# A change to a kernel

A Trainium2 kernel in raw Bass. Each change is traced through the code before it is run; then its result is given, and at the end why.

## The inputs

From the reference program:

~~~python
kernel_name = 'mk_conv_preact_d2_conv_nhwc256_r4_dc814e'
~~~

The reference program's inputs, by name, type and shape:

~~~text
x: float32 [32, 32, 32, 64]
L0_conv_q: float32 [2, 16]
L0_conv_Wk: float32 [64, 32]
L0_conv_Wv: float32 [64, 32]
L0_conv_Wmlp: float32 [32, 4]
L0_conv_alpha: float32 []
L0_conv_We: float32 [4, 3, 3, 64, 64]
L0_conv_be: float32 [4, 64]
L1_conv_t_in_w: float32 [256, 64]
L1_conv_t_conv_w: float32 [128, 4]
L1_conv_t_conv_b: float32 [128]
L1_conv_t_xproj_w: float32 [36, 128]
L1_conv_t_dt_w: float32 [128, 4]
L1_conv_t_dt_b: float32 [128]
L1_conv_t_A_log: float32 [128, 16]
L1_conv_t_D: float32 [128]
L1_conv_t_out_w: float32 [64, 128]
L1_conv_d_in_w: float32 [256, 64]
L1_conv_d_conv_w: float32 [128, 4]
L1_conv_d_conv_b: float32 [128]
L1_conv_d_xproj_w: float32 [36, 128]
L1_conv_d_dt_w: float32 [128, 4]
L1_conv_d_dt_b: float32 [128]
L1_conv_d_A_log: float32 [128, 16]
L1_conv_d_D: float32 [128]
L1_conv_d_out_w: float32 [64, 128]
~~~

## The kernel

This version passes the check below. Parts that the changes do not touch are left out, as marked.

~~~python
from contextlib import ExitStack
import concourse.bass as bass
from concourse import mybir
IMAGES, SIDE, CH = 32, 32, 64
HEADS, DIM_HEAD, EXPERTS, STEPS = 2, 16, 4, 3
PIX = SIDE * SIDE // 2
ROWS2 = SIDE // 2
INNER, STATES, TAPS = 128, 16, 4
SEQS = PIX // SIDE
UNITS = IMAGES * 4
MAIN, ANTI = 3 * 128, 4 * 64
MIX = MAIN + ANTI
PHASES = 2 * STEPS
PAD = TAPS - 1
WIDE = SIDE + PAD
def build(nc, x_in, wk, q, wvT, wmlp, alpha, we, be, mamba_w, out, mid_x, mid_n):
# ... lines 17 to 22 left out
    def sem(name):
        return ctx.enter_context(nc.semaphore(name))
    with ctx:
# ... lines 26 to 58 left out
        two = range(2)
        early = dict(
# ... lines 61 to 64 left out
            dt=[sb(f"dt{b}", [128, SEQS, SIDE]) for b in two],
# ... lines 66 to 90 left out
        for out_par, straight, crossed in ((0, high, low), (1, low, high)):
            expert_loads += [(anti_of(straight, out_par, 0), tap_of(straight, 1)), (anti_of(straight, out_par, 1), tap_of(straight, 2)),
                             (anti_of(crossed, out_par, 0), tap_of(straight, 0))]
# ... lines 94 to 102 left out
        norm_rows = nc.dram_tensor("norm_rows", (IMAGES, 128, ROWS2 * WIDE), f32, kind="Internal").ap()
# ... lines 104 to 201 left out
        def _(dve):
# ... lines 203 to 226 left out
            for par in range(2):
                rows = slice(64 * par, 64 * par + 64)
                for n in range(HEADS):
                    at = 8 * par + 4 * n
# ... lines 231 to 234 left out
            for par in range(2):
                rows = slice(64 * par, 64 * par + 64)
                for n in range(HEADS):
                    at = 64 + 8 * par + 4 * n
# ... lines 239 to 290 left out
def stage1(nc, ctx, memory, x_in, mid_x, norm_rows, c):
# ... lines 292 to 300 left out
    def sem(name):
        return ctx.enter_context(nc.semaphore(name))
    team, two = range(TEAM), range(2)
    fresh = [[sb(f"fresh_{g}{a}", [128, PIX]) for a in team] for g in two]
    xc, padded, shifted, w_mixed, x1, xn = [], [], [], [], [], []
    for g in two:
        xc.append([sb(f"xc_{g}{a}", [128, PIX]) for a in team])
        padded.append([sb(f"pad_{g}{a}", [128, ROWS2, SIDE + 2]) for a in team])
        w_mixed.append([sb(f"wm_{g}{a}", [128, MIX]) for a in team])
        if g == 0:
            mix0 = [sb(f"mix0_{b}", [128, MIX]) for b in two]
            scrap = sb("scrap", [R, PIX])
            mod_w = sb("mod_w", [R, 128])
            sb("spare", [128, 1760])
            shf_00 = sb("shf_00", [128, ROWS2, SIDE + 2])
            map_all = sb("map_all", [128, TEAM, PIX])
            attn_map = sb("attn_map", [128, PIX])
            attn, map_rows = attn_map[0:R, :], attn_map[R:R + 2 * TEAM, :]
    for par in two:
        shifted.append([shf_00 if a == par == 0 else sb(f"shf_{par}{a}", [128, ROWS2, SIDE + 2]) for a in team])
    for g in two:
        x1.append([sb(f"x1_{g}{a}", [128, PIX]) for a in team])
        xn.append([sb(f"xn_{g}{a}", [128, ROWS2, WIDE]) for a in team])
    map_scratch = nc.dram_tensor("map_scratch", (2 * TEAM, PIX), f32, kind="Internal").ap()
    stats = sb("stats", [128, TEAM, 6])
    moments = sb("moments", [128, TEAM, 2])
    gn = sb("gn", [128, 14, TEAM])
    hold = sb("hold", [128, 1])
    top = sb("top", [128, 1])
    neg_top = sb("neg_top", [R, 1])
    parts = sb("parts", [128, 2])
    r = sb("r", [R, 1])
    kmap = sb("kmap", [R, 1])
    ratio = sb("ratio", [R, 1])
    ratios = sb("ratios", [R, TEAM * EXPERTS])
    logit = sb("logit", [128, TEAM, EXPERTS])
    prob = sb("prob", [128, TEAM, EXPERTS])
    col = sb("col", [128, 6, TEAM])
    above = sb("above", [128, TEAM, EXPERTS, EXPERTS])
    equal = sb("equal", [128, TEAM, EXPERTS, EXPERTS])
    rank = sb("rank", [128, TEAM, EXPERTS])
    chosen = sb("chosen", [128, TEAM, EXPERTS])
    wsel = sb("wsel", [128, TEAM, EXPERTS])
    bias_e = sb("bias_e", [128, TEAM, EXPERTS])
    bias = [sb(f"bias_{g}", [128, TEAM]) for g in two]
    allowed = [sb(f"allowed_{g}", [128, TEAM, EXPERTS]) for g in two]
    penalty = [sb(f"penalty_{g}", [128, TEAM, EXPERTS]) for g in two]
    p_route = memory.enter_context(nc.psum_tensor("p_route", [128, 512], f32))
    p_conv = [memory.enter_context(nc.psum_tensor(f"p_conv{a}", [128, 512], f32)) for a in team]
    p_modul = memory.enter_context(nc.psum_tensor("p_modul", [128, 512], f32))
    p_small = memory.enter_context(nc.psum_tensor("p_small", [128, 512], f32))
    p_gn = memory.enter_context(nc.psum_tensor("p_gn", [128, 512], f32))
    P_SWAP, P_SUM, P_LOGIT = slice(0, 1), slice(8, 10), slice(16, 16 + TEAM * EXPERTS)
    P_MEAN, P_VAR = slice(0, TEAM), slice(16, 16 + TEAM)
    fresh_in = [sem(f"s1_fresh{g}") for g in two]
    x_loaded = [sem(f"s1_x_loaded{g}") for g in two]
    stored = [sem(f"s1_stored{g}") for g in two]
    gn_mean_in = sem("s1_gn_mean_in")
    gn_mean = sem("s1_gn_mean")
    gn_var_in = sem("s1_gn_var_in")
    gn_var = sem("s1_gn_var")
    gn_v = sem("s1_gn_v")
    gn_ln = sem("s1_gn_ln")
    gn_rs = sem("s1_gn_rs")
    gn_scale = sem("s1_gn_scale")
    x_norm = sem("s1_x_norm")
    x_out = sem("s1_x_out")
    x_step = sem("s1_x_step")
    x1_ready = sem("s1_x1_ready")
    score_done = sem("s1_score_done")
    top_ready = sem("s1_top_ready")
    swap_done = sem("s1_swap_done")
    neg_top_ready = sem("s1_neg_top_ready")
    exp_done = sem("s1_exp_done")
    parts_ready = sem("s1_parts_ready")
    sum_done = sem("s1_sum_done")
    ratios_ready = sem("s1_ratios_ready")
    logit_done = sem("s1_logit_done")
    mod_w_ready = sem("s1_mod_w_ready")
    modul_done = sem("s1_modul_done")
    map_ready = sem("s1_map_ready")
    map_stored = sem("s1_map_stored")
    map_loaded = sem("s1_map_loaded")
    wexp_in = sem("s1_wexp_in")
    wexp_done = sem("s1_wexp_done")
    wsel_ready = sem("s1_wsel_ready")
    scaled = sem("s1_scaled")
    mix_ready = sem("s1_mix_ready")
# ... lines 389 to 394 stand in the diff
    link = sem("s1_link")
    route = c["route"][:].rearrange("p a m -> p (a m)")
    def ge(eng, s, value):
        if value > 0:
            eng.wait_ge(s, value)
    def each_phase(eng, slot):
        for i in range(BODIES):
            for k in range(PHASES):
                slot(i, k, i > 0 or k == PHASES - 1, i < BODIES - 1 or k < PHASES - 1)
    def norm_made(i, k, before):
        if k in (3, 4) and i < BODIES - 1:
            return (4 * i + k - 1, "in", k - 3)
        if k == 0 and not before:
            return (1, "in", 1)
        if k in (1, 2) and before:
            return (4 * i - 1 + k, "out", k - 1)
        return None
    def norm_applied(i, k, before, after):
        if k == PHASES - 1:
            return (4 * i + 2, "in", 0) if after else None
        if k == 0:
            return (4 * i - 1 if before else 1, "in", 1)
        if k in (1, 2) and before:
            return (4 * i - 1 + k, "out", k - 1)
        return None
    def norm_place(kind, pair):
        return (10 + 2 * pair, 11 + 2 * pair) if kind == "in" else (9, 7)
    def conv_taken(eng, i, k, a):
        if k < PHASES - 2:
            ge(eng, x_step, 16 * i + (4 * k + a + 1))
        else:
            ge(eng, x1_ready, 8 * i + (4 * (k - PHASES + 2) + a + 1))
    def fetch_fresh(sp, body, g):
        for a in team:
            sp.dma_start(fresh[g][a][:], x_in[2 * TEAM * body + TEAM * g + a]).then_inc(fresh_in[g], 16)
    def fetch_first(sp):
        for g in two:
            fetch_fresh(sp, 0, g)
    def store_x(sp, g, body=BODIES - 1):
        sp.wait_ge(x1_ready, 8 * body + 4 * g + 4)
        for a in team:
            sp.dma_start(mid_x[2 * TEAM * body + TEAM * g + a], x1[g][a][:]).then_inc(stored[g], 16)
    def store_norm(sp, g, body=BODIES - 1):
        sp.wait_ge(x_out, 2 * body + g + 1)
        for a in team:
            sp.dma_start(norm_rows[2 * TEAM * body + TEAM * g + a],
                         xn[g][a][:].rearrange("p j w -> p (j w)")).then_inc(stored[g], 16)
    def sync_program(sp):
        def fetch(body, g):
            for a in team:
                sp.dma_start(x1[g][a][:], x_in[2 * TEAM * body + TEAM * g + a]).then_inc(x_loaded[g], 16)
        def spread_map(P):
            sp.wait_ge(map_ready, P + 1)
            sp.dma_start(map_scratch[:], map_rows[:]).then_inc(map_stored, 16)
            ge(sp, padded_ready, 4 * P)
            sp.wait_ge(map_stored, 16 * P + 16)
            for h in two:
                rows = map_scratch[TEAM * h:TEAM * h + TEAM].rearrange("a n -> (a n)")
                sp.dma_start(map_all[CH * h:CH * h + CH, :, :].rearrange("p a n -> p (a n)"),
                             rows.partition_broadcast(CH)).then_inc(map_loaded, 16)
        def slot(i, k, before, after):
            spread_map(i * PHASES + k)
            if k in (0, 1) and after and i < BODIES - 1:
                sp.wait_ge(x_norm, 2 * i + k + 1)
                fetch_fresh(sp, i + 1, k)
            if k in (2, 3) and i:
                store_x(sp, k - 2, i - 1)
                store_norm(sp, k - 2, i - 1)
                sp.wait_ge(stored[k - 2], 32 * TEAM * i)
                fetch(i, k - 2)
        for g in two:
            fetch(0, g)
        each_phase(sp, slot)
    def group_mean(pe, n):
        pe.wait_ge(gn_mean_in, n + 1)
        nc.tensor.matmul(p_gn[:, P_MEAN], c["group_mean"][:], moments[:, :, 0],
                         start=True, stop=True).then_inc(gn_mean, 1)
    def group_var(pe, n):
        pe.wait_ge(gn_var_in, n + 1)
        nc.tensor.matmul(p_gn[:, P_VAR], c["group_mean"][:], gn[:, 2, :],
                         start=True, stop=True).then_inc(gn_var, 1)
    def conv_main(pe, i, k, a):
        g, P = k % 2, i * PHASES + k
        bank = p_conv[a]
        pe.wait_ge(w_ready, 4 * P + a + 1)
        pe.wait_ge(padded_ready, 4 * P + a + 1)
        if k:
            conv_taken(pe, i, k - 1, a)
        elif i:
            conv_taken(pe, i - 1, PHASES - 1, a)
        elif a == 0:
            pe.wait_ge(c["mamba_ready"], 1)
        for dx in range(3):
            for par in two:
                nc.tensor.matmul(bank[CH * par:CH * par + CH, :],
                                 w_mixed[g][a][:, 128 * dx + CH * par:128 * dx + CH * par + CH],
                                 padded[g][a][:, :, dx:dx + SIDE], start=(dx == 0), stop=False)
    def conv_anti(pe, i, k, a):
# ... lines 493 to 498 stand in the diff
                mm = nc.tensor.matmul(bank[CH * par:CH * par + CH, :], w_mixed[g][a][:, at:at + CH],
                                      shifted[par][a][:, :, 1 + n:1 + n + SIDE], start=False, stop=(n == 1))
        mm.then_inc(conv_done, 1)
    def last_conv(pe, a):
        conv_main(pe, BODIES - 1, PHASES - 1, a)
        if a == 2:
            group_mean(pe, 4 * BODIES - 2)
        conv_anti(pe, BODIES - 1, PHASES - 1, a)
        if a == 2:
            group_var(pe, 4 * BODIES - 2)
    def last_norm(pe):
        group_mean(pe, 4 * BODIES - 1)
        group_var(pe, 4 * BODIES - 1)
    def tensor_program(pe, prepare):
        def score(i, k, a):
            g, t = k % 2, k // 2
            P = i * PHASES + k
            if a == 0:
                ge(pe, parts_ready, P)
            if t == 0:
                pe.wait_ge(x_norm, 2 * i + g + 1)
            else:
                pe.wait_ge(x_step, 16 * i + (4 * (k - 2) + a + 1))
            for part in two:
                at = R * part + R // 2 * (a // 2)
                mm = nc.tensor.matmul(p_route[at:at + R // 2, :], route[:, 128 * a + at:128 * a + at + R // 2],
                                      xc[g][a][:], start=(a % 2 == 0), stop=(a % 2 == 1))
            if a == TEAM - 1:
                mm.then_inc(score_done, 1)
        def swap(P):
            pe.wait_ge(top_ready, P + 1)
            nc.tensor.matmul(p_small[:, P_SWAP], c["neg_swap"][:], top[:], start=True, stop=True).then_inc(swap_done, 1)
        def total(P):
            pe.wait_ge(parts_ready, P + 1)
            nc.tensor.matmul(p_small[:, P_SUM], c["both_par"][:], parts[:], start=True, stop=True).then_inc(sum_done, 1)
        def logits(P):
            pe.wait_ge(ratios_ready, P + 1)
            nc.tensor.matmul(p_small[:, P_LOGIT], c["ones"][0:R, :], ratios[:], start=True, stop=True).then_inc(logit_done, 1)
        def modulation(P):
            pe.wait_ge(mod_w_ready, P + 1)
            ge(pe, map_ready, P)
            nc.tensor.matmul(p_modul[:], mod_w[:], attn[:], start=True, stop=True).then_inc(modul_done, 1)
        def slot(i, k, before, after):
            norm = norm_made(i, k, before)
            P = i * PHASES + k
            last = (i, k - 1) if k else (i - 1, PHASES - 1)
            runs_conv = k > 0 or before
            if runs_conv:
                conv_main(pe, *last, 0)
            score(i, k, TEAM - 1)
            if runs_conv:
                conv_anti(pe, *last, 0)
            swap(P)
            if norm:
                group_mean(pe, norm[0])
            if runs_conv:
                conv_main(pe, *last, 1)
            else:
                prepare(pe, 0)
            total(P)
            if norm:
                group_var(pe, norm[0])
            if runs_conv:
                conv_anti(pe, *last, 1)
            else:
                prepare(pe, 1)
            logits(P)
            modulation(P)
            if runs_conv:
                for a in (2, 3):
                    conv_main(pe, *last, a)
                    conv_anti(pe, *last, a)
            else:
                prepare(pe, 2)
            if after:
                for a in range(TEAM - 1):
                    score(*((i, k + 1) if k < PHASES - 1 else (i + 1, 0)), a)
        pe.wait_ge(c["const_built"], 4)
        group_mean(pe, 0)
        group_var(pe, 0)
        pe.wait_ge(c["route_ready"], 1)
        for a in range(TEAM - 1):
            score(0, 0, a)
        pe.wait_ge(c["const_built"], 10)
        pe.wait_ge(zeroed, ZEROS)
        pe.wait_ge(zeroed_dve, ZEROS_DVE)
        each_phase(pe, slot)
    def group_root(act, n):
        act.wait_ge(gn_v, n + 1)
        nc.scalar.activation(gn[:, 4, :], gn[:, 3, :], ACT.Ln).then_inc(gn_ln, 1)
        act.wait_ge(gn_ln, n + 1)
        nc.scalar.activation(gn[:, 5, :], gn[:, 4, :], ACT.Exp, scale=-0.5).then_inc(gn_rs, 1)
    def norm_apply(act, n, kind, pair):
        act.wait_ge(gn_scale, n + 1)
        scale, shifted_by = norm_place(kind, pair)
        for a in team:
            src, dst = ((fresh[pair][a][:], xc[pair][a][:]) if kind == "in" else
                        (x1[pair][a][:].rearrange("p (j w) -> p j w", w=SIDE), xn[pair][a][:, :, PAD:]))
            o = nc.scalar.activation(dst, src, ACT.Identity, scale=gn[:, scale, a:a + 1], bias=gn[:, shifted_by, a:a + 1])
        o.then_inc(x_norm if kind == "in" else x_out, 1)
    def shift(act, P, g, a):
        ge(act, conv_done, 4 * (P - 1) + a + 1)
        act.wait_ge(padded_ready, 4 * P + a + 1)
# ... lines 602 to 609 stand in the diff
            shift(act, BODIES * PHASES - 1, 1, a)
    def last_root(act, g):
        group_root(act, 4 * BODIES - 2 + g)
    def last_apply(act, g):
        norm_apply(act, 4 * BODIES - 2 + g, "out", g)
    def scalar_program(act, prepare):
        def step_out(i, k, a):
            g = k % 2
            act.wait_ge(conv_done, 4 * (i * PHASES + k) + a + 1)
            nc.scalar.activation(xc[g][a][:], p_conv[a][:], ACT.Identity,
                                 bias=bias[g][:, a:a + 1]).then_inc(x_step, 1)
        def scale_experts(P, a):
            ge(act, w_ready, 4 * P + a - 1)
            b = a % 2
            nc.scalar.mul(mix0[b][:], c["we"][:, 0, :], wsel[:, a, 0:1]).then_inc(scaled, 1)
        def slot(i, k, before, after):
            P, g = i * PHASES + k, k % 2
            made, applied = norm_made(i, k, before), norm_applied(i, k, before, after)
            steps = 1 <= k <= PHASES - 2
            act.wait_ge(neg_top_ready, P + 1)
            ge(act, modul_done, P)
            nc.scalar.activation(attn[:], p_route[0:R, :], ACT.Exp, bias=neg_top[:],
                                 accum_out=parts[0:R, 1:2]).then_inc(exp_done, 1)
            if steps:
                step_out(i, k - 1, 0)
            if P:
                shift(act, P - 1, 1 - g, 2)
                shift(act, P - 1, 1 - g, 3)
            if made:
                group_root(act, made[0])
            act.wait_ge(wexp_in, P + 1)
            nc.scalar.activation(prob[:], logit[:], ACT.Exp, scale=1.0 / 1.5).then_inc(wexp_done, 1)
            if steps:
                step_out(i, k - 1, 1)
            act.wait_ge(modul_done, P + 1)
            ge(act, map_stored, 16 * P)
            nc.scalar.activation(map_rows[:], p_modul[0:2 * TEAM, :], ACT.Identity, bias=1.0).then_inc(map_ready, 1)
            if P == 0:
                prepare(act)
                act.wait_ge(*c["experts_loaded"])
            act.wait_ge(wsel_ready, P + 1)
            scale_experts(P, 0)
            scale_experts(P, 1)
            if applied:
                norm_apply(act, *applied)
            if steps:
                step_out(i, k - 1, 2)
            scale_experts(P, 2)
            scale_experts(P, 3)
            if steps:
                step_out(i, k - 1, 3)
            shift(act, P, g, 0)
            shift(act, P, g, 1)
        group_root(act, 0)
        norm_apply(act, 0, "in", 0)
        act.wait_ge(zeroed, ZEROS)
        each_phase(act, slot)
    def gpsimd_program(pool):
        for g in two:
            for a in team:
# ... lines 670 to 684 stand in the diff
        n_links[0] += 1
        ins.then_inc(link, 1)
        dve.wait_ge(link, n_links[0])
    def norm_moments(dve, src):
        for a in team:
            st = nc.vector.bn_stats(stats[:, a, :], src[a][:])
        chain(dve, st)
        nc.vector.memset(hold[:], 0.0)
        for a in team:
            ag = nc.vector.bn_aggr(moments[:, a, :], stats[:, a, :])
        ag.then_inc(gn_mean_in, 1)
    def norm_variance_in(dve, n, free=None):
        dve.wait_ge(gn_mean, n + 1)
        if free:
            ge(dve, *free)
        chain(dve, nc.vector.tensor_copy(gn[:, 0, :], p_gn[:, P_MEAN]))
        chain(dve, nc.vector.tensor_tensor(gn[:, 1, :], moments[:, :, 0], gn[:, 0, :], ALU.subtract))
        chain(dve, nc.vector.tensor_tensor(gn[:, 2, :], gn[:, 1, :], gn[:, 1, :], ALU.mult))
        nc.vector.tensor_tensor(gn[:, 2, :], gn[:, 2, :], moments[:, :, 1], ALU.add).then_inc(gn_var_in, 1)
    def norm_variance(dve, n):
        dve.wait_ge(gn_var, n + 1)
        nc.vector.tensor_scalar(gn[:, 3, :], p_gn[:, P_VAR], 1e-5, None, ALU.add).then_inc(gn_v, 1)
    def norm_scale(dve, n, kind="out", pair=0):
        scale, shifted_by = norm_place(kind, pair)
        dve.wait_ge(gn_rs, n + 1)
        for src_r, dst_r in ((5, 8), (8, scale)):
            chain(dve, nc.vector.tensor_tensor(gn[:, 6, :], gn[:, src_r, :], gn[:, src_r, :], ALU.mult))
            chain(dve, nc.vector.tensor_tensor(gn[:, 6, :], gn[:, 6, :], gn[:, 3, :], ALU.mult))
            chain(dve, nc.vector.tensor_scalar(gn[:, 6, :], gn[:, 6, :], -0.5, 1.5, ALU.mult, ALU.add))
            chain(dve, nc.vector.tensor_tensor(gn[:, dst_r, :], gn[:, 6, :], gn[:, src_r, :], ALU.mult))
        nc.vector.scalar_tensor_tensor(gn[:, shifted_by, :], gn[:, 0, :], -1.0, gn[:, scale, :],
                                       ALU.mult, ALU.mult).then_inc(gn_scale, 1)
    def step_last(dve, i, g, some):
        k = 2 * (STEPS - 1) + g
        dve.wait_ge(x_loaded[g], 16 * TEAM * i + 16 * TEAM)
        for a in some:
            dve.wait_ge(conv_done, 4 * (i * PHASES + k) + a + 1)
            nc.vector.scalar_tensor_tensor(x1[g][a][:], p_conv[a][:], bias[g][:, a:a + 1], x1[g][a][:],
                                           ALU.add, ALU.add).then_inc(x1_ready, 1)
    def x1_complete(dve, i, g):
        dve.wait_ge(x1_ready, 8 * i + 4 * g + 4)
    def mix_first(dve, P, g, a):
        dve.wait_ge(scaled, 4 * P + a + 1)
        nc.vector.scalar_tensor_tensor(mix0[a % 2][:], c["we"][:, 1, :], wsel[:, a, 1:2], mix0[a % 2][:],
                                       ALU.mult, ALU.add).then_inc(mix_ready, 1)
    def mix_second(dve, P, g, a):
        dve.wait_ge(mix_ready, 8 * P + (1, 2, 5, 6)[a])
        nc.vector.scalar_tensor_tensor(mix0[a % 2][:], c["we"][:, 2, :], wsel[:, a, 2:3], mix0[a % 2][:],
                                       ALU.mult, ALU.add).then_inc(mix_ready, 1)
    def mix_last(dve, P, g, a):
        dve.wait_ge(mix_ready, 8 * P + (3, 4, 7, 8)[a])
        ge(dve, conv_done, 4 * (P - 2) + a + 1)
        nc.vector.scalar_tensor_tensor(w_mixed[g][a][:], c["we"][:, 3, :],
                                       wsel[:, a, 3:4], mix0[a % 2][:], ALU.mult, ALU.add).then_inc(w_ready, 1)
    def norm_first(dve):
        nc.vector.memset(top[64:128, :], 0.0).then_inc(zeroed_dve, 1)
        nc.vector.memset(parts[64:128, :], 0.0).then_inc(zeroed_dve, 1)
        dve.wait_ge(fresh_in[0], 16 * TEAM)
        norm_moments(dve, fresh[0])
        norm_variance_in(dve, 0)
        norm_variance(dve, 0)
        norm_scale(dve, 0, "in", 0)
        for a in team:
            nc.vector.memset(shifted[0][a][:, 0, :], 0.0).then_inc(zeroed_dve, 1)
            nc.vector.memset(shifted[1][a][:, ROWS2 - 1, :], 0.0).then_inc(zeroed_dve, 1)
    def last_vector(dve, part):
        last, n = (BODIES - 1, 1), 4 * BODIES - 1
        if part == 0:
            norm_moments(dve, x1[0])
            norm_variance_in(dve, n - 1, (x_out, 2 * BODIES - 2))
            norm_variance(dve, n - 1)
            norm_scale(dve, n - 1)
            step_last(dve, *last, (2, 3))
            x1_complete(dve, *last)
            norm_moments(dve, x1[1])
        elif part == 1:
            norm_variance_in(dve, n, (x_out, 2 * BODIES - 1))
        elif part == 2:
            norm_variance(dve, n)
        else:
            norm_scale(dve, n)
    def vector_program(dve, prepare):
        def slot(i, k, before, after):
# ... lines 768 to 825 left out
            ge(dve, modul_done, P)
# ... lines 827 to 852 left out
            ge(dve, w_ready, 4 * P)
# ... lines 854 to 877 left out
    return dict(
# ... lines 879 to 882 left out
        p_conv=p_conv, x_norm=x_norm, conv_done=conv_done, w_ready=w_ready, padded_ready=padded_ready,
        map_ready=map_ready, map_stored=map_stored, exp_done=exp_done, parts_ready=parts_ready,
        modul_done=modul_done, x1_ready=x1_ready, stored=stored, gn_v=gn_v)
def stage2(nc, ctx, memory, mid_x, norm_rows, out, c, early, s1):
# ... lines 887 to 891 left out
    HALF = SIDE // 2
# ... lines 893 to 911 left out
    def sem(name):
        return ctx.enter_context(nc.semaphore(name))
    two, four = range(2), range(4)
# ... lines 915 to 923 left out
    rows_out = sb("rows_out", [128, SIDE, ROWS2])
    gated = [sb(f"gated{b}", [128, PIX]) for b in two]
    cols_in = sb("cols_in", [128, SIDE, ROWS2 + 2])
    resid = sb("resid", [128, PIX])
    result = sb("result", [128, ROWS2, SIDE])
# ... lines 929 to 938 left out
    conv_done = sem("conv_done")
# ... lines 940 to 946 left out
    dt_ready = sem("dt_ready")
    dtx_ready = sem("dtx_ready")
    skip_added = sem("skip_added")
    padded = sem("padded")
# ... lines 951 to 967 left out
    def ge(eng, s, value):
        if value > 0:
            eng.wait_ge(s, value)
# ... lines 971 to 998 left out
    def spread_chunk(sp, u, k):
        ge(sp, read_done, PAIRS * u + k + 1 - PAIRS)
# ... lines 1001 to 1003 left out
    def spread_first(sp):
# ... lines 1005 to 1007 left out
        sp.wait_ge(s1["conv_done"], 92)
# ... lines 1009 to 1014 left out
    def fetch_norm(sp, image, before):
        for h in two:
            ge(sp, z_done, before + h)
# ... lines 1018 to 1058 left out
    def project_conv(pe, u, unit):
# ... lines 1060 to 1064 left out
        ge(pe, left, u - 2)
        ge(pe, rows_copied, u)
        if m == ROWS:
            for pair in two:
                mm = nc.tensor.matmul(p_a[:], w_rows[:, pair, :],
                                      rows_of(half)[:, :, PAD - 2 * pair:PAD - 2 * pair + SIDE],
                                      start=(pair == 0), stop=(pair == 1))
        else:
            for p, terms in ((0, ((0, 0), (1, 1), (2, 2))), (1, ((3, 0), (4, 1)))):
                for n, shift in terms:
                    mm = nc.tensor.matmul(p_a[:, 256 * p:256 * p + 256], w_cols[:, n, :],
                                          cols_in[:, HALF * half:HALF * half + HALF, 2 - shift:2 - shift + ROWS2],
                                          start=(shift == 0), stop=((n, shift) == terms[-1]))
        mm.then_inc(conv_done, 1)
    def project_z(pe, u, unit):
        m, half, _ = unit
        ge(pe, dt_ready, u)
# ... lines 1082 to 1115 left out
    def tensor_program(pe):
        def add_skip(u, b, unit):
            ge(pe, gated_done, u)
# ... lines 1119 to 1122 left out
        def project_out(u, b, unit, rows_used):
# ... lines 1124 to 1129 left out
            else:
                pe.wait_ge(resid_loaded, 16 * unit[2] + 16)
                nc.tensor.matmul(p_a[:, 0:256], ident[:],
                                 resid[:].rearrange("p (j w) -> p w j", w=SIDE)[:, HALF * half:HALF * half + HALF, :],
# ... lines 1134 to 1139 left out
        def slot(u, b, before, unit, after, later):
            for s in range(N):
# ... lines 1142 to 1149 left out
                if s == AT["project_in"] and later:
                    if u == 2:
                        pe.wait_ge(padded, 1)
# ... lines 1153 to 1166 left out
    def in_order(bank, m):
        if m == ROWS:
            return bank[:].rearrange("p (q t) -> p q t", t=SIDE)
        return bank[:].rearrange("p (r w j) -> p w j r", r=2, w=HALF)
    def same_shape(ap, m):
        if m == ROWS:
            return ap.rearrange("p (q t) -> p q t", t=SIDE)
        return ap.rearrange("p (w j r) -> p w j r", w=HALF, r=2)
    def silus(act, u, b, unit):
        m = unit[0]
        act.wait_ge(conv_done, u + 1)
        ge(act, skip_added, u - 1)
        ge(act, dtx_ready, u - 1)
# ... lines 1180 to 1182 left out
        ge(act, gated_done, u - 3)
# ... lines 1184 to 1188 left out
    def copy_rows(act, u, b):
        ge(act, rows_stored, 32 * (u - 1))
        act.wait_ge(bc_done, u + 1)
        nc.scalar.copy(bc_rows[b][:], p_a[0:2 * STATES, :]).then_inc(rows_copied, 1)
    def copy_dt(act, u, b):
        act.wait_ge(dt_summed, u + 1)
        ge(act, decay_done, N * (u - 1))
        nc.scalar.copy(dt[b][:].rearrange("p q t -> p (q t)"), p_b[:]).then_inc(dt_ready, 1)
    def copy_dtx(act, u, b):
        act.wait_ge(dtx_ready, u + 1)
        ge(act, drive_done, len(BY_DVE) * u)
        nc.scalar.copy(p_dtx[:], dtx[b][:]).then_inc(dtx_copied, 1)
    def soft_step(act, u, m, k):
        if k == 0:
            act.wait_ge(dtraw_done, u + 1)
            ge(act, dt_summed, u)
# ... lines 1205 to 1212 left out
    def decay(act, u, b, m, s):
        if s == 0:
            act.wait_ge(dt_ready, u + 1)
        ge(act, scan_done, PAIRS * u + s // 2 + 1 - DEEP // 2)
        nc.scalar.activation(decays[:, s % DEEP, :].rearrange("p (q t) -> p q t", t=SIDE)[:, :, 1:],
                             dt[b][:, :, 1:], ACT.Exp, scale=wa[m][:, s:s + 1]).then_inc(decay_done, 1)
    def move_drive(act, u, s):
        n = BY_POOL.index(s)
        act.wait_ge(pool_drive_done, len(BY_POOL) * u + n + 1)
        ge(act, scan_done, PAIRS * u + s // 2 - 1)
        nc.scalar.copy(p_drive[:, s % 4:s % 4 + 2, :], pool_drive[n][:]).then_inc(drive_moved, 1)
# ... lines 1224 to 1237 left out
    def scalar_program(act, last_root, last_apply):
        def leave_rows(u, b, unit):
# ... lines 1240 to 1244 left out
            ge(act, cols_ready, image)
            nc.scalar.copy(rows_out[rows, :, :].rearrange("p w j -> p j w"),
                           p_a[rows, :].rearrange("p (j w) -> p j w", w=SIDE)).then_inc(left, 1)
        def leave_cols(u, unit):
            _, half, image = unit
            act.wait_ge(proj_done, u + 1)
            ge(act, out_stored, 16 * image)
            cols = slice(HALF * half, HALF * half + HALF)
            nc.scalar.copy(result[:, :, cols].rearrange("p j w -> p w j"),
                           p_a[:, 0:256].rearrange("p (w j) -> p w j", w=HALF)).then_inc(left, 1)
        def hold_rows(rows_unit, cols_unit):
# ... lines 1256 to 1258 left out
            nc.scalar.copy(cols_in[:, :, 2:], rows_out[:]).then_inc(cols_ready, 1)
# ... lines 1260 to 1301 left out
    def gpsimd_program(pool):
        def read_states(u, b, s):
            pool.wait_ge(bc_loaded[s // CHUNK], 16 * u + 16)
            ge(pool, y_added, N * u + s + 2 - DEEP)
# ... lines 1306 to 1310 left out
        def make_dtx(u, b):
            pool.wait_ge(dt_ready, u + 1)
            ge(pool, dtx_copied, u - 1)
            nc.gpsimd.tensor_tensor(dtx[b][:], dt[b][:].rearrange("p q t -> p (q t)"), xconv[b][:],
                                    ALU.mult).then_inc(dtx_ready, 1)
        def make_drive(u, b, s):
# ... lines 1317 to 1320 left out
            ge(pool, drive_moved, len(BY_POOL) * (u - 1) + n + 1)
# ... lines 1322 to 1337 left out
    def zero_decays(dve):
        dve.wait_ge(s1["padded_ready"], 96)
        dve.wait_ge(s1["map_stored"], 16 * 24)
        dve.wait_ge(s1["modul_done"], 24)
        nc.vector.memset(decays[:].rearrange("p s (q t) -> p s q t", t=SIDE)[:, :, :, 0:1], 0.0).then_inc(decay_zeroed, 1)
    def vector_program(dve, last_norm):
        def make_drives(u, p):
# ... lines 1345 to 1347 left out
            ge(dve, scan_done, PAIRS * u + p - 1)
            nc.vector.tensor_tensor(p_drive[:, 2 * (p % 2):2 * (p % 2) + 2, :], bc_all[p][:, :, 0, :],
                                    p_dtx[:].unsqueeze(1).broadcast_to([128, 2, PIX]), ALU.mult).then_inc(drive_done, 1)
        def scan_pair(u, p):
# ... lines 1352 to 1356 left out
            ge(dve, read_done, PAIRS * u + p + 1 - DEEP // 2)
# ... lines 1358 to 1362 left out
        def apply_gate(u, b, unit):
            dve.wait_ge(y_added, N * u + N)
            dve.wait_ge(gate_ready, u + 1)
            ge(dve, proj_done, u - 1)
            nc.vector.tensor_tensor(gated[b][:], gate[gate_of(unit)][:], p_y[:], ALU.mult).then_inc(gated_done, 1)
        def slot(u, b, before, unit, after, later):
            if u == 1:
                for g in two:
                    dve.wait_ge(s1["stored"][g], STORED)
                nc.vector.memset(cols_in[:, :, 0:2], 0.0).then_inc(padded, 1)
# ... lines 1373 to 1399 left out
def kernel(**inputs):
# ... lines 1401 to 1417 left out
    for par in range(2):
        main = [we[:, par - out_par + 1] for out_par in range(2)]
        main = np.stack(main, axis=2).transpose(3, 0, 1, 2, 4).reshape(64, 4, 384)
        anti = we[:, 2 if par == 0 else 0].transpose(2, 0, 1, 3).reshape(64, 4, 192)
# ... lines 1422 to 1450 left out
~~~

## The check

Each version is built for the chip and then run in the instruction-level simulator with its race detector on. The run must end, and the outputs must be finite and agree with the reference within bounds. A version can fail by a data race, a semaphore race, a deadlock, NaN or inf, wrong values, a read of memory that it has not written, or a refusal by the build. The simulator fills memory that was never written with NaN and refuses most reads of bytes that still belong to an earlier tile.

## Change 1, to the kernel above

~~~diff
--- before.py
+++ after.py
@@ -389,6 +389,7 @@
     w_ready = sem("s1_w_ready")
     padded_ready = sem("s1_padded_ready")
     shifted_ready = sem("s1_shifted_ready")
+    crossed_ready = sem("s1_crossed_ready")
     conv_done = sem("s1_conv_done")
     zeroed = sem("s1_zeroed")
     zeroed_dve = sem("s1_zeroed_dve")
@@ -493,6 +494,8 @@
         g, P = k % 2, i * PHASES + k
         bank = p_conv[a]
         pe.wait_ge(shifted_ready, 4 * P + a + 1)
+        if a > 1:
+            pe.wait_ge(crossed_ready, 4 * P + 2 * a - 2)
         for n in two:
             for par in two:
                 at = MAIN + 128 * par + CH * n
@@ -602,8 +605,9 @@
         for par, source, there, here in ((0, slice(64, 128), slice(1, ROWS2), slice(0, ROWS2 - 1)),
                                          (1, slice(0, 64), slice(0, ROWS2 - 1), slice(1, ROWS2))):
             crossed = slice(64 * par, 64 * par + 64)
-            nc.scalar.copy(shifted[par][a][source, there, 1:], padded[g][a][source, here, 1:])
-            o = nc.scalar.copy(shifted[par][a][crossed, there, 1:], padded[g][a][source, here, :SIDE + 1])
+            o = nc.scalar.copy(shifted[par][a][source, there, 1:], padded[g][a][source, here, 1:])
+            if a < 2:
+                o = nc.scalar.copy(shifted[par][a][crossed, there, 1:], padded[g][a][source, here, :SIDE + 1])
         o.then_inc(shifted_ready, 1)
     def last_shifts(act):
         for a in (2, 3):
@@ -670,15 +674,28 @@
                 nc.gpsimd.memset(padded[g][a][:, :, 0:1], 0.0).then_inc(zeroed, 1)
                 nc.gpsimd.memset(padded[g][a][:, :, SIDE + 1:], 0.0).then_inc(zeroed, 1)
                 nc.gpsimd.memset(xn[g][a][:, :, 0:PAD], 0.0).then_inc(zeroed, 1)
+        def cross(P, g, a):
+            ge(pool, conv_done, 4 * (P - 1) + a + 1)
+            pool.wait_ge(padded_ready, 4 * P + 4)
+            ge(pool, crossed_ready, 4 * P + 2 * a - 4)
+            nc.gpsimd.tensor_copy(shifted[0][a][0:64, 1:ROWS2, 1:],
+                                  padded[g][a][64:128, 0:ROWS2 - 1, :SIDE + 1]).then_inc(crossed_ready, 1)
+            pool.wait_ge(crossed_ready, 4 * P + 2 * a - 3)
+            nc.gpsimd.tensor_copy(shifted[1][a][64:128, 0:ROWS2 - 1, 1:],
+                                  padded[g][a][0:64, 1:ROWS2, :SIDE + 1]).then_inc(crossed_ready, 1)
         def slot(i, k, before, after):
             P, g = i * PHASES + k, k % 2
             pool.wait_ge(map_loaded, 32 * P + 32)
+            ge(pool, crossed_ready, 4 * P)
             for a in team:
                 ge(pool, conv_done, 4 * (P - 2) + a + 1)
                 nc.gpsimd.tensor_tensor(padded[g][a][:, :, 1:SIDE + 1],
                                         map_all[:, a, :].rearrange("p (j w) -> p j w", j=ROWS2),
                                         xc[g][a][:].rearrange("p (j w) -> p j w", j=ROWS2),
                                         ALU.mult).then_inc(padded_ready, 1)
+            for a in (2, 3):
+                cross(P, g, a)
+            pool.wait_ge(crossed_ready, 4 * P + 4)
         each_phase(pool, slot)
     n_links = [0]
     def chain(dve, ins):
~~~

### Trace

1. The diff, hunk by hunk.
- Hunk 1 adds one semaphore, `crossed_ready`.
- Hunk 2 makes `conv_anti` on PE wait `crossed_ready >= 4P+2a-2` for a = 2, 3, before it reads `shifted[par][a]` and `w_mixed`.
- Hunk 3 changes `shift` on ACT. The crossed copy into `shifted[par][a]` stays only for a < 2, and `shifted_ready` is carried by the last copy.
- Hunk 4 adds `cross` on Pool: two `tensor_copy` per a in (2, 3) from `padded[g][a]` to `shifted[0][a]` and `shifted[1][a]`. It also adds waits on `crossed_ready` at the start and end of the Pool slot.

2. Geometry. The old ACT crossed copy for par 0 used source 64:128, there 1:16, here 0:15, crossed 0:64. The new first copy writes `shifted[0][a][0:64, 1:ROWS2, 1:]` from `padded[g][a][64:128, 0:ROWS2 - 1, :SIDE + 1]`, which is the same set of elements. For par 1 the old copy used source 0:64, there 0:15, here 1:16, crossed 64:128, and the second copy matches. Both sides are [64, 15, 33], since width 34 from column 1 gives 33 and `:SIDE+1` gives 33. Values are unchanged.

3. Operand legality. Source and destination are f32 in SBUF with starts at partitions 0 and 64 and three dimensions. Pool touches no PSUM. Dim 0 steps one partition at a time, and the later dims stay inside a row (16 x 34 = 544 elements). The Trainium skill lists `tensor_copy` among Pool's operations. It does not say that a source starting at another partition than the destination is refused.

4. `crossed_ready` counts. Each phase adds four: a=2 makes 4P+1 and 4P+2, a=3 makes 4P+3 and 4P+4. Inside `cross`, `ge(pool, crossed_ready, 4 * P + 2 * a - 4)` asks for 4P at a=2 and 4P+2 at a=3, and the middle wait asks for 4P+1 and 4P+3. PE asks for 4P+2 and 4P+4.
- P=0: values 1 to 4, PE waits 2 and 4.
- P=11: values 45 to 48, PE waits 46 and 48.
- P=23: values 93 to 96, PE waits 94 and 96.
Only Pool increments, and it waits for each increment before issuing the next, so no two increments can stand in for each other.

5. Does `cross` read finished `padded` data? `pool.wait_ge(padded_ready, 4 * P + 4)` requires all four products of this phase. This matters because the Trainium skill (GPSIMD engine reference) warns that consecutive Pool instructions do not order the Q7 cores against each other. The wait supplies that order for columns 1 to 32.

6. Column 0 is also read, through `:SIDE + 1`, and was written by the Pool memsets that increment `zeroed`. Pool itself has no printed wait on `zeroed`. Is that read unordered? At P=0 Pool first runs `pool.wait_ge(map_loaded, 32)`. SP issues those loads after `map_stored`, issued after `map_ready >= 1`. ACT raises `map_ready` inside `each_phase`, after `act.wait_ge(zeroed, ZEROS)`. The memsets therefore happen before the read through ACT and SP. Column 33 is not read by `cross`.

7. Writes to `shifted[par][2..3]` against PE reads of the previous phase. `shifted` has one copy for both g. `cross` starts with `ge(pool, conv_done, 4 * (P - 1) + a + 1)`; at P=1 it asks for 3 and 4, at P=11 for 43 and 44, at P=23 for 91 and 92. PE attaches `conv_done` to the last matmul of `conv_anti` for that a, and the TensorE page states that matmuls complete in program order. The old readers are finished. At P=0 the values are -1 and 0, so no wait is made, and no convolution has read yet.

8. ACT and Pool both write `shifted[par][a]` in the same phase. For par 0 ACT writes partitions 64:128 and Pool 0:64; for par 1 ACT writes 0:64 and Pool 64:128. They are disjoint. The DVE zero rows are row 0 of `shifted[0]` and row 15 of `shifted[1]`, while Pool writes rows 1 to 15 and 0 to 14. Those are disjoint too, and PE waits `zeroed_dve`.

9. ACT's `shifted_ready`. For a >= 2, `o` is now the par 1 straight copy, still one increment per call, so the PE value 4P+a+1 stands. The par 0 straight copy comes earlier on ACT's strict FIFO, and the semaphore rides on the later engine instruction. For a < 2, all four copies and the last increment are as they were. `o` is assigned on every path.

10. Next overwrite of `padded[g][a]`, at phase P+2. Pool waits `conv_done >= 4P+a+1`, and that convolution itself waited for both `shifted_ready` and `crossed_ready`. In addition `ge(pool, crossed_ready, 4 * P)` at the slot start covers Pool's own reads. `map_all` is not read by `cross`, so SP's reuse after `padded_ready` is unaffected.

11. Does the new Pool wait on `conv_done` close a cycle? In Pool slot P, `cross` for a=3 needs `conv_done` 4P, from PE slot P, where `conv_anti(P-1, 3)` runs after `modulation(P)`. That convolution needs `crossed_ready` 4(P-1)+4 from Pool slot P-1, `shifted_ready` 4P from ACT's early `shift(act, P - 1, 1 - g, 3)` in slot P, and `padded_ready` and `w_ready` of phase P-1. Its `conv_taken` for phase P-2 concerns outputs consumed one slot earlier. None needs Pool's crossing of phase P.

12. By hand: P=0 has no wait on a convolution, so Pool reaches 4. PE slot 1 runs the convolutions of phase 0, with the a=2 and a=3 waits at 2 and 4. Pool slot 1 forms `padded[1]`, whose `conv_done` values are not positive, then waits 3 and 4, which PE slot 1 supplies. At P=6 (i=1, k=0), `before` is true, so `last` is phase 5 and the same order holds.

13. The end. Pool slot 23 waits `conv_done` 91 and 92, supplied by PE slot 23 before `last_conv`. `last_conv` then waits `crossed_ready` 94 and 96. ACT's `last_shifts` still gives 95 and 96 on `shifted_ready`. There is no cycle here.

14. Stage 2 may lie over stage 1 memory, and `zero_decays` waits only `padded_ready >= 96`, `map_stored` and `modul_done`. Pool's crossing of phase 23 now runs after `padded_ready` 96. Is a byte of it already released? It reads `padded[1][2..3]` and writes `shifted[par][2..3]`, columns 1 to 33. PE's phase 23 convolution reads all those bytes afterwards (`dx:dx + SIDE`, and `1 + n:1 + n + SIDE` with n = 0, 1). Any write over them that is ordered after PE's reads is also ordered after `cross`, since PE waits for `crossed_ready`. `spread_first` at 92 is under the same bound only for the crossing of phase 22. Most of the stage 2 allocations that could lie over these tensors are left out.

15. Early side: at P=0 Pool writes `shifted[par][2..3]` in slot 0, where ACT had done so in its slot 1. An alias with setup scratch would matter. The printed stage 1 allocation lists `shifted` with its own names, and DVE already memsets its rows in `norm_first`. The setup bodies are left out, and nothing printed shows an alias.

16. Resources: no SBUF or PSUM growth and one more semaphore against the 256 on the core, of which some are reserved. The printed names leave ample room, though the full total cannot be formed.

17. Weighing. The riskiest new accesses are the column 0 read, closed by the chain `act.wait_ge(zeroed, ZEROS)` to `map_loaded`, and the late crossing at P=23, closed by `pe.wait_ge(crossed_ready, 4 * P + 2 * a - 2)`. Counts, ranges and liveness all agree. The remaining doubt is in omitted allocation and setup lines. The forecast is that the version passes.

Verdict before the run: it passes the check (chance of passing: 90 in 100).

### Result

The version passed the check.

## Why change 1 passed

A near version failed with a data race:

~~~text
RaceCondition: Serialization hazard (Pool instruction with Q7 core 0 writing SBUF partitions 64-79 then Pool instruction with Q7 core 4 writing SBUF partitions 64-79): the earlier instruction is Pool instruction #231 and engine Pool is only synchronized with Pool instructions through #230 when the current instruction issues; two Q7 cores both reading, or both writing, the same 16 SBUF partitions at the same time can corrupt data and hang the Pool engine (seen on trn2 hardware). Make the Pool engine wait for the earlier instruction's completion before it issues the current one.
Earlier instruction:
[cut]
~~~

From that version to this one:

~~~diff
--- before.py
+++ after.py
@@ -696,4 +696,5 @@
             for a in (2, 3):
                 cross(P, g, a)
+            pool.wait_ge(crossed_ready, 4 * P + 4)
         each_phase(pool, slot)
     n_links = [0]
~~~

The easiest place to break is the hand-over after Pool's last crossing. In `cross`, the second copy writes `shifted[1][a][64:128, ...]`. By the settled rule, a Pool instruction's Q7 cores are counted from the start partition of its operand, so core 0 writes partitions 64-79 there. In an instruction starting at partition 0, core 4 owns those partitions. Two cores may then write the same 16 partitions at once. The message states that hazard, and it is real on trn2.

Between phases, `ge(pool, crossed_ready, 4 * P)` already stands before the next `tensor_tensor`. Inside a phase, `padded_ready` 4P+4 and the `crossed_ready` waits separate the copies. After P=23 no next slot exists, so only `pool.wait_ge(crossed_ready, 4 * P + 4)`, that is 96, makes Pool wait.

The near version lacks exactly that line. Its message has core 0 writing 64-79 in #231, Pool synchronized only through #230, and a later core 4 write. The earlier instruction is likely the last crossing copy: 24 memsets plus 24 phases of 8 gives 216 stage 1 Pool instructions, and 15 omitted earlier ones would make 231. The later one is likely Pool's first following work that starts at partition 0; its text is cut.

The trace in hindsight. The forecast was right, but its steps 4, 5 and 13 never closed the hazard that the near version met. Step 5 orders a producer before its reader; no step counts the Q7 cores from partition 64 or asks what Pool runs after P=23. Step 1 lists the end wait, and no later step says why it is needed.

Step 10 is false in "that convolution itself waited for both": `if a > 1` makes only a = 2, 3 wait on `crossed_ready`. It is harmless, since Pool crosses only those two. Step 14 says that PE reads all those bytes "afterwards", but `conv_main` reads `padded` with no wait on `crossed_ready`; only `conv_anti` waits. Its bound therefore holds only for writes ordered after `conv_anti`, for example through `conv_done`.

Steps 14 and 15 rested on omitted allocation and setup, and step 16 guessed "ample room". The pass settles these, and step 3's start-partition doubt, for the build and simulator only; the chip is not run.

To carry over. When Pool instructions with operands starting at partition 64 join ones starting at 0, count the Q7 cores from each start, and find a completion wait between every such neighbouring pair, including the last before the next stage.
